# A change to a kernel

A Trainium2 kernel in raw Bass. Each change is traced through the code before it is run; then its result is given, and at the end why.

## The inputs

From the reference program:

~~~python
kernel_name = 'mk_flamingo_gated_d1_seqx_r8_4f330a'
~~~

The reference program's inputs, by name, type and shape:

~~~text
x: float32 [4, 256, 256]
ctx_1024: float32 [4, 64, 128]
mask_BxS2_bf1: bool [4, 64]
g_xattn: float32 [1]
g_ffn: float32 [1]
L0_xattn_Wq: float32 [256, 2048]
L0_xattn_Wk: float32 [128, 1024]
L0_xattn_Wv: float32 [128, 1024]
L0_xattn_Wo: float32 [2048, 256]
L0_ffn_gate_w: float32 [4, 256]
L0_ffn_w1: float32 [4, 512, 256]
L0_ffn_w3: float32 [4, 512, 256]
L0_ffn_w2: float32 [4, 256, 512]
L0_ffn_sw1: float32 [256, 256]
L0_ffn_sw3: float32 [256, 256]
L0_ffn_sw2: float32 [256, 256]
~~~

## The kernel

This version passes the check below. Parts that the changes do not touch are left out, as marked.

~~~python
import math
from contextlib import ExitStack
import concourse.bass as bass
from concourse import mybir
F32 = mybir.dt.float32
F32R = mybir.dt.float32r
BF16 = mybir.dt.bfloat16
I32 = mybir.dt.int32
U32 = mybir.dt.uint32
U8 = mybir.dt.uint8
ALU = mybir.AluOpType
ACT = mybir.ActivationFunctionType
AX = mybir.AxisListType
P = 128
NB, T, D = 4, 256, 256
S, DV = 64, 128
NH, NG, HD = 16, 8, 128
KD = D // P
NT = NB * T // P
TPB = T // P
NE, H, HS = 4, 512, 256
JE, JS = H // P, HS // P
NM = JS + NE * JE
SW = NH * S
KVQ = 2 * HD + 2 * D
UPC = 2 * KD * P
FFC = UPC + D
REG = 4 * SW * KD
# ... lines 29 to 35 stand in the diff
HALVES = [(0, 4), (4, 8)]
GROUPS = [(0, 6), (6, 8)]
def wait(eng, sem, n):
    if isinstance(n, int) and n <= 0:
        return
    eng.wait_ge(sem, n)
def build(nc, x, ctxT_kv0, mask, gates, kvq, wo, gwT, ffn, ident_c, before_c, out):
    with ExitStack() as ctx:
        def sb(name, shape, dt=F32):
            return ctx.enter_context(nc.sbuf_tensor(name, shape, dt))
        def sem(name):
            return ctx.enter_context(nc.semaphore(name))
        reg = sb("reg", [P, NB, REG], F32R)
        reg_at = nc.sbuf_base - NB * REG * 4
        def over(name, b, at, shape, dt):
            return nc.alloc_sbuf_tensor_at(name, shape, dt, offset=reg_at + (b * REG + at) * 4)
# ... lines 52 to 54 left out
        PT_hi = sb("PT_hi", [P, NG, P], F32R)
        PT_lo = sb("PT_lo", [P, NG, P], F32R)
        w_hi = sb("w_hi", [P, JS, FFC], F32R)
        w_lo = sb("w_lo", [P, JS, FFC], F32R)
# ... lines 59 to 65 stand in the diff
        bias = sb("bias", [P, NB * S], F32R)
        onerow = sb("onerow", [P, P], F32R)
        anyvalid = sb("anyvalid", [P, NB])
        tga = sb("tga", [P, NB])
# ... lines 70 to 73 left out
        stats = sb("stats", [P, NT * 6])
        mv = sb("mv", [P, NT * 2])
# ... lines 76 to 86 stand in the diff
        den = sb("den", [P, TPB, NH])
        rcp = sb("rcp", [P, TPB, NH])
        logits = sb("logits", [P, NT, NE])
        lmax = sb("lmax", [P, NT])
        lsub = sb("lsub", [P, NT, NE])
        lexp = sb("lexp", [P, NT, NE])
        lsum = sb("lsum", [P, NT])
        lrcp = sb("lrcp", [P, NT])
# ... lines 95 to 98 left out
        keep = sb("keep", [P, NT, NE])
        rest = sb("rest", [P, NT, NE])
        comb = sb("comb", [P, NT * NE])
        cres = sb("cres", [P, NT * NE])
        place = sb("place", [P, NT * NE], I32)
        slot = sb("slot", [P, NT * NE], I32)
# ... lines 105 to 111 stand in the diff
        ones16 = sb("ones16", [P, P], BF16)
        ones4 = sb("ones4", [P, NE])
# ... lines 114 to 124 left out
        wgt_tab = sb("wgt_tab", [P, NCOL])
# ... lines 126 to 128 left out
        VO_hi = reg[:, :, 4 * SW:6 * SW].rearrange("p b (g n) -> p b g n", g=NG)
        VO_lo = reg[:, :, 6 * SW:8 * SW].rearrange("p b (g n) -> p b g n", g=NG)
        WE = JE * FFC
        e_hi = reg[:, :, 0:WE]
        e_lo = reg[:, :, WE:2 * WE]
        SP = 2 * WE
        spot = over("spot", 0, SP, [P, NT * NE, P], BF16)
        s_hid = over("s_hid", 1, SP, [P, 2, HS], F32)
# ... lines 137 to 144 stand in the diff
        x_blk = probs[:, 0, :].rearrange("p (s n) -> p s n", s=4)
        y_blk = probs[:, 1, :].rearrange("p (s n) -> p s n", s=4)
        raw_kvq = raw
        raw_wo = probs[:, 0, :].rearrange("p (s n) -> p s n", s=2)
        VT = probs[:, 1, 0:2 * NB * S].rearrange("p (s n) -> p s n", s=2)
# ... lines 150 to 155 left out
        x2d = nc.dram_tensor("x2d", (NT * P, D), F32, kind="Internal").ap()
        bankP, bankQ, bankR, bankS = [ctx.enter_context(nc.psum_tensor(f"bank{c}", [P, 2, 512], F32)) for c in "PQRS"]
        scores_ps = [bankP, bankQ]
        up_ps = [bankP, bankQ]
# ... lines 160 to 168 stand in the diff
        kvq_ld = [sem(f"kvq_ld{i}") for i in range(2)]
        wo_ld = [sem(f"wo_ld{i}") for i in range(2)]
        ffn_ld = [sem(f"ffn_ld{i}") for i in range(RS)]
# ... lines 172 to 180 left out
        xn_ok, xt_ps, xt_hi, xt_lo = sem("xn_ok"), sem("xt_ps"), sem("xt_hi"), sem("xt_lo")
        sc_half, mx_half, sub_half, exp_half = sem("sc_half"), sem("mx_half"), sem("sub_half"), sem("exp_half")
        sc_ps, mx_ok, sub_ok, exp_ok = sem("sc_ps"), sem("mx_ok"), sem("sub_ok"), sem("exp_ok")
# ... lines 184 to 192 stand in the diff
        route, spot_ok, sel_ok, comb_ok, wpart = sem("route"), sem("spot_ok"), sem("sel_ok"), sem("comb_ok"), sem("wpart")
        selw_ok, tok_ps, wgt_ps, cnt_ps, list_ok = sem("selw_ok"), sem("tok_ps"), sem("wgt_ps"), sem("cnt_ps"), sem("list_ok")
        tokt_ok, wgt_ok, tok_ok = sem("tokt_ok"), sem("wgt_ok"), sem("tok_ok")
# ... lines 196 to 200 left out
        u_ps, h_silu, h_gate, h_ps, h_hi, h_lo, y_ps, y_ok, y_add = [sem(n) for n in (
            "u_ps", "h_silu", "h_gate", "h_ps", "h_hi", "h_lo", "y_ps", "y_ok", "y_add")]
        def split3(eng, acc, l_hi, l_lo, r_hi, r_lo, start, stop, **kw):
            eng.matmul(acc, l_hi, r_hi, start=start, stop=False, **kw)
            eng.matmul(acc, l_hi, r_lo, start=False, stop=False, **kw)
            return eng.matmul(acc, l_lo, r_hi, start=False, stop=stop, **kw)
        def by_head(ap):
            return ap.rearrange("p (h s) -> p h s", s=S)
        def xtile(n):
            return x_sb[:, bass.ds(n * D, D)]
        def cols(n):
            return slice(n * P, (n + 1) * P)
        block = ctx.enter_context(nc.Block())
        @block.sync
        def _(sp):
            def load_kvq(g, s):
                sp.wait_ge(kv_ps, g - 1)
                sp.wait_ge(wq_lo, g - 1)
                sp.dma_start(raw_kvq[:, s, :], kvq[bass.ds(g, 1), :, :].rearrange("g p n -> p (g n)")).then_inc(kvq_ld[s], 16)
            def load_wo(g, s):
# ... lines 221 to 231 stand in the diff
            sp.dma_start(raw_wo[:, 0, :], wo[0]).then_inc(wo_ld[0], 16)
            sp.dma_start(raw_wo[:, 1, :], wo[1]).then_inc(wo_ld[1], 16)
            sp.dma_start(mask_u8[:, :], mask).then_inc(const_ld, 16)
# ... lines 235 to 242 left out
            load_wo(3, 1)
            with sp.Fori(2, NG // 2) as it:
# ... lines 245 to 278 stand in the diff
            sp.wait_ge(base_st, 16 * NT)
            sp.wait_ge(y_add, 16 * NBLK)
        @block.tensor
        def _(pe):
# ... lines 283 to 328 left out
            def scores_half(n, hf):
# ... lines 330 to 337 left out
                return mm
            def scores(n):
                pe.wait_ge(xt_lo, n // TPB + 1)
# ... lines 341 to 365 stand in the diff
                for k in range(KD):
                    for i, half in enumerate((xT_hi, xT_lo)):
                        mm = pe.matmul(turn_ps[:, 0:2 * NE], half[:, k, cols(n)], gw[:, k, :], start=k + i == 0, stop=k + i == KD)
# ... lines 369 to 392 left out
            def places(h):
# ... lines 394 to 399 left out
                for t in range(t1 - 1):
                    a = max(t + 1, t0)
                    mm = pe.matmul(place_ps[:, a:t1, :], ones16[:, :], keep16[:, t, :].unsqueeze(1).to_broadcast([P, t1 - a, NE]),
                                   start=False, stop=t == t1 - 2, skip_group_check=True)
                mm.then_inc(place_done, 1)
                if h == 1:
                    for t in range(NT):
# ... lines 407 to 413 stand in the diff
                                       start=t + e + v0 == 0, stop=t == NT - 1, skip_group_check=True)
                mm.then_inc(done, 1)
# ... lines 416 to 444 left out
            def down_block(i, e):
                pe.wait_ge(h_lo, i + 1)
                wait(pe, y_ok, i)
                hi = e_hi[:, bass.ds(e, 1), :].rearrange("p a (j c) -> p (a j) c", c=FFC)
# ... lines 449 to 455 stand in the diff
            heads(0)
            with pe.Fori(1, NG // 2 - 1) as it:
# ... lines 458 to 472 left out
            scores_half(0, 1).then_inc(sc_ps, 1)
            turn_x(1)
# ... lines 475 to 545 stand in the diff
            shared_up(7)
            shared_turn(6)
            shared_down(6)
            turn_block(0)
# ... lines 550 to 564 stand in the diff
                    down_block(i - 2, e[i - 2])
            turn_hidden(NBLK - 1)
            down_block(NBLK - 2, e[NBLK - 2])
            down_block(NBLK - 1, e[NBLK - 1])
        @block.scalar
        def _(act):
# ... lines 571 to 597 left out
            def normal_x(b):
                wait(act, xt_ps, b)
                for n in range(b * TPB, (b + 1) * TPB):
                    act.activation(xn0[:, n % TPB, :], xtile(n), ACT.Identity, bias=mrneg[:, n:n + 1],
                                   scale=rstd[:, n:n + 1]).then_inc(xn_ok, 1)
            def split_x(b):
                act.wait_ge(xt_ps, b + 1)
                act.copy(xT_hi[:, :, b * TPB * P:(b + 1) * TPB * P].rearrange("p k (t n) -> p t k n", n=P),
                         turn_ps.rearrange("p (t k n) -> p t k n", t=TPB, k=KD)).then_inc(xt_hi, 1)
# ... lines 607 to 630 stand in the diff
                act.activation(s_hid[:, n % 2, :], su_ps[n % 2][:, 0:HS], ACT.Silu).then_inc(s_silu, 1)
            def shared_split(n):
                act.wait_ge(s_ps, n + 1)
                wait(act, s_dn, n - 1)
                act.copy(sT_hi[:, n % 2, :], sh_ps).then_inc(s_hi, 1)
            def shared_out(n):
                act.wait_ge(s_dn, n + 1)
                wait(act, xf_ok, n - 1)
                act.activation(s_y[:, n % 2, :], sd_ps, ACT.Copy, scale=tg[:, 1:2]).then_inc(s_out, 1)
# ... lines 640 to 651 left out
            def column_of(i):
                if i == 0:
                    act.wait_ge(list_ok, 1)
# ... lines 655 to 662 stand in the diff
            act.wait_ge(const_ld, 80)
            act.activation(tg[:, :], gates_sb[:, :], ACT.Tanh).then_inc(tg_ok, 1)
            act.copy(gw[:, :, 0:NE], gw_sb[:, :].rearrange("p (k e) -> p k e", k=KD)).then_inc(gwhi_ok, 1)
# ... lines 666 to 678 left out
            for hf, ready, done in ((0, sub_half, exp_half), (1, sub_ok, exp_ok)):
                act.wait_ge(ready, 1)
                act.activation(first_tile[:, hf, :], first_tile[:, hf, :], ACT.Exp, scale=SCALE).then_inc(done, 1)
                if hf == 0:
                    split_x(1)
# ... lines 684 to 758 stand in the diff
                    split_hidden(i - 1)
                if i + 1 < NBLK:
# ... lines 761 to 768 left out
        def _(dve):
# ... lines 770 to 811 left out
            def maximum(n):
                dve.wait_ge(sc_ps, n + 1)
                dve.tensor_reduce(mx[:, n % 2, :], by_head_ps(n), AX.X, ALU.max).then_inc(mx_ok, 1)
            def less_max(n):
                dve.wait_ge(mx_ok, n + 1)
                wait(dve, pt_ps, 2 * (n - 1))
                dve.tensor_tensor(by_head(probs[:, n % 2, :]), by_head_ps(n), mx[:, n % 2, :].unsqueeze(2).to_broadcast([P, NH, S]),
                                  ALU.subtract).then_inc(sub_ok, 1)
            def denominator(n):
                dve.wait_ge(exp_ok, n + 1)
                dve.tensor_reduce(den[:, n % 2, :], by_head(probs[:, n % 2, :]), AX.X, ALU.add).then_inc(den_ok, 1)
            def reciprocal(n):
                dve.wait_ge(den_ok, n + 1)
                wait(dve, p_ok, n - 1)
                dve.reciprocal(rcp[:, n % 2, :], den[:, n % 2, :]).then_inc(rcp_ok, 1)
            def finish_x(h):
                t0, t1 = HALVES[h]
                dve.wait_ge(st1, t1)
                for n in range(t0, t1):
                    dve.bn_aggr(mv[:, n * 2:n * 2 + 2], stats[:, n * 6:n * 6 + 6]).then_inc(mv_ok, 1)
                dve.wait_ge(mv_ok, t1)
# ... lines 833 to 848 stand in the diff
            def aggregate(n):
                dve.wait_ge(st2, n + 1)
                dve.bn_aggr(mv2[:, n * 2:n * 2 + 2], stats2[:, n * 6:n * 6 + 6]).then_inc(mv2_ok, 1)
            def split_x2(n):
                dve.wait_ge(x2_hi, n + 1)
                dve.tensor_tensor(xT_lo[:, :, cols(n)], turn_ps[:, 0:D].rearrange("p (k n) -> p k n", k=KD),
                                  xT_hi[:, :, cols(n)].bitcast(F32), ALU.subtract).then_inc(x2_lo, 1)
            def read_logits(n):
                dve.wait_ge(lg_ps, n + 1)
                dve.tensor_reduce(logits[:, n, :], turn_ps[:, 0:2 * NE].rearrange("p (i e) -> p e i", i=2), AX.X, ALU.add).then_inc(lg_rd, 1)
            def shared_gate(n):
                dve.wait_ge(s_silu, n + 1)
                dve.tensor_tensor(s_hid[:, n % 2, :], su_ps[n % 2][:, HS:2 * HS], s_hid[:, n % 2, :], ALU.mult).then_inc(s_gate, 1)
            def shared_split(n):
                dve.wait_ge(s_hi, n + 1)
# ... lines 864 to 870 stand in the diff
                dve.wait_ge(lg_rd, t1)
                dve.wait_ge(made_ok, 2)
                dve.tensor_reduce(lmax[:, t0:t1], lg, AX.X, ALU.max).then_inc(route, 1)
# ... lines 874 to 891 left out
                dve.wait_ge(wpart, h * 3 + 1)
                dve.tensor_tensor(rest[:, t0:t1, :], rest[:, t0:t1, :], from_end[:, t0:t1].unsqueeze(2).to_broadcast([P, nt, NE]),
                                  ALU.mult).then_inc(wpart, 1)
# ... lines 895 to 902 stand in the diff
                                  ALU.add).then_inc(route, 1)
# ... lines 904 to 948 stand in the diff
                dve.tensor_scalar(nblk[:, :], count_i[:, :], 7, None, ALU.logical_shift_right).then_inc(route, 1)
                dve.wait_ge(route, k + 2)
                dve.tensor_tensor_scan(blk_end[:, :], ones4[:, :], nblk[:, :], 0.0, ALU.mult, ALU.add).then_inc(route, 1)
# ... lines 952 to 970 left out
            def read_weights():
                dve.wait_ge(wgt_ps, 1)
                dve.tensor_reduce(wgt_tab[:, 0:NE * NJ].rearrange("p (e j) -> p e j", e=NE),
                                  tab_ps[:, :, 2:5, :].rearrange("p e v j -> p e j v"), AX.X, ALU.add).then_inc(wgt_ok, 1)
            def tokens_of(i):
                c = dve.value_load(col[0:1, i:i + 1], min_val=0, max_val=NCOL - 1)
                dve.tensor_copy(tok[:, i:i + 1], tok_tab[:, bass.ds(c, 1)]).then_inc(tok_ok, 1)
# ... lines 978 to 1031 left out
            dve.tensor_tensor(gw[:, :, NE:], gw_sb[:, :].rearrange("p (k e) -> p k e", k=KD), gw[:, :, 0:NE].bitcast(F32), ALU.subtract).then_inc(gwlo_ok, 1)
            less_max(1)
# ... lines 1034 to 1148 stand in the diff
            def split_wq(g, s):
                pool.wait_ge(wq_hi, g + 1)
                pool.tensor_tensor(w_lo[:, s, 0:2 * D], raw_kvq[:, s, 2 * HD:KVQ], w_hi[:, s, 0:2 * D].bitcast(F32),
                                   ALU.subtract).then_inc(wq_lo, 1)
            def finish_x(h):
# ... lines 1154 to 1157 left out
                pool.tensor_tensor(mrneg[:, t0:t1], mneg[:, t0:t1], rstd[:, t0:t1], ALU.mult).then_inc(mrneg_ok, 1)
            def normal_p(n):
# ... lines 1160 to 1196 stand in the diff
                                        in_offset=bass.IndirectOffsetOnAxis(ap=tok[:, i:i + 1], axis=0),
# ... lines 1198 to 1225 left out
            split_w(0)
            normal_p(0)
# ... lines 1228 to 1279 stand in the diff
    import concourse.bacc as bacc
# ... lines 1281 to 1302 left out
        "ffn": np.concatenate(tiles, axis=0),
# ... lines 1304 to 1316 left out
~~~

## The check

Each version is built for the chip and then run in the instruction-level simulator with its race detector on. The run must end, and the outputs must be finite and agree with the reference within bounds. A version can fail by a data race, a semaphore race, a deadlock, NaN or inf, wrong values, a read of memory that it has not written, or a refusal by the build. The simulator fills memory that was never written with NaN and refuses most reads of bytes that still belong to an earlier tile.

## Change 1, to the kernel above

~~~diff
--- before.py
+++ after.py
@@ -29,7 +29,7 @@
 NBLK = 2 * NT + NE - 1
 NJ = NT
 NCOL = NE * NJ + NE - 1
-RS = 2
+RS = 4
 SCALE = float(HD) ** -0.5
 EPS = 1e-5
 MASKED = 1e30
@@ -59,7 +59,7 @@
         raw = sb("raw", [P, RS, FFC])
         probs = sb("probs", [P, TPB, SW])
         xn0 = sb("xn0", [P, TPB, D])
-        xn2 = sb("xn2", [P, 4, D])
+        xn2 = sb("xn2", [P, 2, D])
         ident = sb("ident", [P, P])
         before = sb("before", [P, NE * NE])
         mask_u8 = sb("mask_u8", [P, NB * S], U8)
@@ -76,11 +76,12 @@
         stats2 = sb("stats2", [P, NT * 6])
         mv2 = sb("mv2", [P, NT * 2])
         vare = sb("vare", [P, NT])
-        vare2 = sb("vare2", [P, NT])
         rstd = sb("rstd", [P, NT])
         mneg = sb("mneg", [P, NT])
         mrneg = sb("mrneg", [P, NT])
         rstd2 = sb("rstd2", [P, NT])
+        mrneg2 = sb("mrneg2", [P, NT])
+        vare2 = sb("vare2", [P, NT])
         mhalf = sb("mhalf", [P, NT])
         euler = sb("euler", [P, NT * NE])
         mx = sb("mx", [P, TPB, NH])
@@ -105,7 +106,6 @@
         blk = sb("blk", [P, NT * NE], I32)
         hit = sb("hit", [P, NT * NE, NJ], BF16)
         val = sb("val", [P, NT * NE, 5], BF16)
-        sel = sb("sel", [P, NT * NE, 5, NJ], BF16)
         iota_j = sb("iota_j", [P, P])
         iota_i = sb("iota_i", [P, NBLK])
         earlier = sb("earlier", [P, P], BF16)
@@ -137,8 +137,9 @@
         s_y = over("s_y", 1, SP + 512, [P, 2, D], F32)
         sT_hi = over("sT_hi", 1, SP + 1024, [P, 2, HS], F32R)
         sT_lo = over("sT_lo", 1, SP + 1536, [P, 2, HS], F32R)
-        hT_hi = over("hT_hi", 2, SP, [P, 2, H], F32R)
-        hT_lo = over("hT_lo", 2, SP + 1024, [P, 2, H], F32R)
+        hT = over("hT", 2, SP, [P, 2, 2, H], F32R)
+        hT_hi, hT_lo = hT[:, :, 0, :], hT[:, :, 1, :]
+        sel = over("sel", 2, SP + 1024, [P, NT * NE, 5, NJ], BF16)
         gT_hi = over("gT_hi", 3, SP, [P, 2, KD * P], F32R)
         gT_lo = over("gT_lo", 3, SP + 512, [P, 2, KD * P], F32R)
         hid_f = over("hid_f", 3, SP + 1024, [P, 2, H], F32)
@@ -160,9 +161,10 @@
         su_ps = [bankP[:, 0, :], bankP[:, 1, :]]
         sh_ps, sd_ps = bankQ[:, 0, 0:HS], bankQ[:, 1, 0:D]
         turn_ps = bankS[:, 0, :]
-        pv_acc = bankS[:, 1, 0:D]
+        y_acc = bankS[:, 1, 0:D]
+        pv_acc = [bankP[:, 0, 0:D] if n == NT - 2 else y_acc for n in range(NT)]
         place_ps = bankR[:, 0, 0:NT * NE].rearrange("p (t e) -> p t e", e=NE)
-        count_ps = bankR[:, 0, 64:64 + NE]
+        count_ps = bankS[:, 0, 0:NE]
         tab_ps = bankR[:, 1, 0:NE * 5 * NJ].rearrange("p (e v j) -> p e v j", e=NE, v=5)
         hid_ps = [bankR[:, 0, :], bankR[:, 1, :]]
         ctx_ld, x_ld, const_ld = sem("ctx_ld"), sem("x_ld"), sem("const_ld")
@@ -184,9 +186,9 @@
         den_ok, rcp_ok, p_ok = sem("den_ok"), sem("rcp_ok"), sem("p_ok")
         pt_ps, pt_hi, pt_lo = sem("pt_ps"), sem("pt_hi"), sem("pt_lo")
         pv_ps, x1_ok, st2, mv2_ok = sem("pv_ps"), sem("x1_ok"), sem("st2"), sem("mv2_ok")
-        vare2_ok, rstd2_ok, xn2_ok = sem("vare2_ok"), sem("rstd2_ok"), sem("xn2_ok")
+        vare2_ok, rstd2_ok, mrneg2_ok, xn2_ok = sem("vare2_ok"), sem("rstd2_ok"), sem("mrneg2_ok"), sem("xn2_ok")
         x2_ps, x2_hi, x2_lo = sem("x2_ps"), sem("x2_hi"), sem("x2_lo")
-        x2_st = [sem(f"x2_st{i}") for i in range(4)]
+        x2_st = [sem(f"x2_st{i}") for i in range(2)]
         wf_hi, wf_lo = sem("wf_hi"), sem("wf_lo")
         lg_ps, lg_rd = sem("lg_ps"), sem("lg_rd")
         lsub_ok, lexp_ok, keep_ok, place_done = sem("lsub_ok"), sem("lexp_ok"), sem("keep_ok"), sem("place_done")
@@ -221,11 +223,13 @@
                 sp.wait_ge(vo_ps, (g - 1) * 2)
                 sp.dma_start(raw_wo[:, s, :], wo[bass.ds(g, 1), :, :].rearrange("g p n -> p (g n)")).then_inc(wo_ld[s], 16)
             def load_ffn(m):
-                wait(sp, wf_lo, m - RS + 1)
-                sp.dma_start(raw[:, m % RS, :], ffn[m]).then_inc(ffn_ld[m % RS], 16)
+                if m >= RS:
+                    sp.wait_ge(wf_lo, m - RS + 1)
+                s = (m + 2) % RS
+                sp.dma_start(raw[:, s, :], ffn[m]).then_inc(ffn_ld[s], 16)
             def store_x2(n):
                 sp.wait_ge(xn2_ok, n + 1)
-                sp.dma_start(x2d[cols(n), :], xn2[:, n % 4, :]).then_inc(x2_st[n % 4], 16)
+                sp.dma_start(x2d[cols(n), :], xn2[:, n % 2, :]).then_inc(x2_st[n % 2], 16)
             sp.dma_start(ctx_kv0[:, :], ctxT_kv0).then_inc(ctx_ld, 16)
             sp.dma_start(raw_kvq[:, 0, 2 * HD:], kvq[0, :, 2 * HD:]).then_inc(kvq_ld[0], 16)
             sp.dma_start(raw_kvq[:, 1, :], kvq[1]).then_inc(kvq_ld[1], 16)
@@ -245,34 +249,18 @@
                 for s in range(2):
                     load_kvq(it * 2 + s, s)
                     load_wo(it * 2 + s, s)
+            load_ffn(0)
+            load_ffn(1)
             sp.wait_ge(wq_lo, NG)
             sp.wait_ge(kv_ps, NG)
-            load_ffn(0)
-            load_ffn(1)
-            load_ffn(2)
-            load_ffn(3)
+            for m in range(2, 6):
+                load_ffn(m)
             store_x2(0)
-            load_ffn(4)
-            load_ffn(5)
-            store_x2(1)
-            load_ffn(6)
-            load_ffn(7)
-            store_x2(2)
-            load_ffn(8)
-            load_ffn(9)
-            store_x2(3)
-            load_ffn(10)
-            store_x2(4)
-            load_ffn(11)
-            load_ffn(12)
-            store_x2(5)
-            load_ffn(13)
-            load_ffn(14)
-            store_x2(6)
-            load_ffn(15)
+            for n in range(1, 7):
+                load_ffn(2 * n + 4)
+                store_x2(n)
+                load_ffn(2 * n + 5)
             store_x2(7)
-            load_ffn(16)
-            load_ffn(17)
             for n in range(NT):
                 sp.wait_ge(xf_ok, n + 1)
                 sp.dma_start(out[cols(n), :], xtile(n)).then_inc(base_st, 16)
@@ -341,25 +329,36 @@
                 wait(pe, sub_ok, n - 1)
                 scores_half(n, 0)
                 scores_half(n, 1).then_inc(sc_ps, 1)
-            def turn_p(n):
-                pe.wait_ge(p_ok, n + 1)
+            def turn_p(n, q):
+                if q == 0:
+                    pe.wait_ge(p_ok, n + 1)
+                for g in range(NG // 2):
+                    c = (q * NG // 2 + g) * P
+                    mm = pe.transpose(bankR[:, q, g * P:(g + 1) * P], probs[:, n % 2, c:c + P], ident[:, :])
+                mm.then_inc(pt_ps, 1)
+            def attend(n, q):
+                if q == 0:
+                    wait(pe, x1_ok, min(n, NT - 2))
+                    if n == NT - 2:
+                        pe.wait_ge(sub_ok, NT - 1)
+                pe.wait_ge(pt_lo, n * 2 + q + 1)
+                for g in range(q * NG // 2, (q + 1) * NG // 2):
+                    mm = split3(pe, pv_acc[n], PT_hi[:, g, :], PT_lo[:, g, :], VO_hi[:, n // TPB, g, :], VO_lo[:, n // TPB, g, :],
+                                g == 0, g == NG - 1)
+                if q == 1:
+                    mm.then_inc(pv_ps, 1)
+            def attend_and_turn(n):
                 for q in range(2):
-                    for g in range(NG // 2):
-                        c = (q * NG // 2 + g) * P
-                        mm = pe.transpose(bankR[:, q, g * P:(g + 1) * P], probs[:, n % 2, c:c + P], ident[:, :])
-                    mm.then_inc(pt_ps, 1)
-            def attend(n):
-                for q in range(2):
-                    pe.wait_ge(pt_lo, n * 2 + q + 1)
-                    for g in range(q * NG // 2, (q + 1) * NG // 2):
-                        mm = split3(pe, pv_acc, PT_hi[:, g, :], PT_lo[:, g, :], VO_hi[:, n // TPB, g, :], VO_lo[:, n // TPB, g, :],
-                                    g == 0, g == NG - 1)
-                mm.then_inc(pv_ps, 1)
+                    attend(n, q)
+                    if n + 1 < NT:
+                        turn_p(n + 1, q)
+                    if q == 0 and n >= 2:
+                        gate_logits(n - 2)
             def turn_x2(n):
                 pe.wait_ge(xn2_ok, n + 1)
                 wait(pe, lg_rd, n)
                 for k in range(KD):
-                    mm = pe.transpose(turn_ps[:, k * P:(k + 1) * P], xn2[:, n % 4, k * P:(k + 1) * P], ident[:, :])
+                    mm = pe.transpose(turn_ps[:, k * P:(k + 1) * P], xn2[:, n % 2, k * P:(k + 1) * P], ident[:, :])
                 mm.then_inc(x2_ps, 1)
             def gate_logits(n):
                 pe.wait_ge(x2_lo, n + 1)
@@ -407,7 +406,7 @@
                         mm = pe.matmul(count_ps, ones16[:, :], keep16[:, t, :], start=False, stop=t == NT - 1, skip_group_check=True)
                     mm.then_inc(cnt_ps, 1)
             def table(v0, v1, ready, done):
-                pe.wait_ge(ready, len(GROUPS))
+                pe.wait_ge(ready, 1)
                 for t in range(NT):
                     for e in range(NE):
                         mm = pe.matmul(tab_ps[:, e, v0:v1, :], spot[:, t * NE + e, :], sel[:, t * NE + e, v0:v1, :],
@@ -449,7 +448,7 @@
                 lo = e_lo[:, bass.ds(e, 1), :].rearrange("p a (j c) -> p (a j) c", c=FFC)
                 for j in range(JE):
                     o = slice(j * P, (j + 1) * P)
-                    mm = split3(pe, pv_acc, hT_hi[:, i % 2, o], hT_lo[:, i % 2, o], hi[:, j, UPC:FFC], lo[:, j, UPC:FFC],
+                    mm = split3(pe, y_acc, hT_hi[:, i % 2, o], hT_lo[:, i % 2, o], hi[:, j, UPC:FFC], lo[:, j, UPC:FFC],
                                 j == 0, j == JE - 1)
                 mm.then_inc(y_ps, 1)
             keys_values(0, 0, 0)
@@ -475,71 +474,53 @@
             scores(1)
             scores(2)
             pe.wait_ge(vo_lo, 2 * NG)
-            turn_p(0)
+            turn_p(0, 0)
+            turn_p(0, 1)
+            turn_x(2)
             scores(3)
-            turn_x(2)
-            attend(0)
-            turn_p(1)
+            attend_and_turn(0)
+            pe.wait_ge(xt_lo, 3)
+            turn_x(3)
             scores(4)
-            attend(1)
-            pe.wait_ge(xt_lo, 3)
+            attend_and_turn(1)
+            pe.wait_ge(xt_lo, 4)
             turn_x2(0)
-            turn_p(2)
             pe.wait_ge(gwlo_ok, 1)
-            gate_logits(0)
-            scores(5)
-            pe.wait_ge(lg_rd, 1)
-            turn_x(3)
-            attend(2)
-            pe.wait_ge(xt_lo, 4)
-            turn_x2(1)
-            turn_p(3)
-            gate_logits(1)
-            scores(6)
-            attend(3)
-            turn_x2(2)
-            turn_p(4)
-            gate_logits(2)
-            scores(7)
-            attend(4)
-            turn_x2(3)
-            turn_p(5)
-            gate_logits(3)
-            attend(5)
+            for n in range(2, 5):
+                scores(n + 3)
+                attend_and_turn(n)
+                turn_x2(n - 1)
+            attend_and_turn(5)
             turn_x2(4)
-            turn_p(6)
-            gate_logits(4)
-            attend(6)
+            attend_and_turn(6)
             turn_x2(5)
+            attend_and_turn(7)
+            turn_x2(6)
             pe.wait_ge(wf_lo, JS)
             pe.wait_ge(sub_ok, NT)
+            pe.wait_ge(x1_ok, NT - 1)
             shared_up(0)
-            turn_p(7)
-            gate_logits(5)
+            gate_logits(6)
             shared_up(1)
             shared_turn(0)
-            attend(7)
-            turn_x2(6)
+            places(0)
+            turn_x2(7)
             shared_down(0)
-            gate_logits(6)
+            gate_logits(7)
             shared_up(2)
             shared_turn(1)
-            turn_x2(7)
             shared_down(1)
-            places(0)
-            gate_logits(7)
+            places(1)
             shared_up(3)
             shared_turn(2)
             shared_down(2)
-            places(1)
             shared_up(4)
+            table(0, 2, sel_ok, tok_ps)
             shared_turn(3)
             shared_down(3)
-            table(0, 2, sel_ok, tok_ps)
             shared_up(5)
             shared_turn(4)
             shared_down(4)
-            table(2, 5, selw_ok, wgt_ps)
             shared_up(6)
             shared_turn(5)
             shared_down(5)
@@ -550,15 +531,20 @@
             shared_turn(7)
             shared_down(7)
             e = [expert_of(0)]
-            pe.wait_ge(wf_lo, NM)
+            pe.wait_ge(wf_lo, NM - JE)
             pe.wait_ge(s_out, NT)
-            pe.wait_ge(wgt_ok, 1)
             for i in range(NBLK):
                 if i + 1 < NBLK:
                     e.append(expert_of(i + 1))
+                if i == NJ:
+                    pe.wait_ge(wf_lo, NM)
                 up_block(i, e[i])
+                if i == 2:
+                    pe.wait_ge(wgt_ok, 1)
                 if i > 0:
                     turn_hidden(i - 1)
+                if i == 1:
+                    table(2, 5, selw_ok, wgt_ps)
                 if i + 1 < NBLK:
                     turn_block(i + 1)
                 if i > 1:
@@ -607,24 +593,30 @@
             def exponent(n):
                 act.wait_ge(sub_ok, n + 1)
                 act.activation(probs[:, n % 2, :], probs[:, n % 2, :], ACT.Exp, scale=SCALE).then_inc(exp_ok, 1)
-            def split_p(n):
-                for q in range(2):
-                    act.wait_ge(pt_ps, n * 2 + q + 1)
-                    act.copy(PT_hi[:, q * NG // 2:(q + 1) * NG // 2, :],
-                             bankR[:, q, :].rearrange("p (g n) -> p g n", n=P)).then_inc(pt_hi, 1)
+            def split_p(n, q):
+                act.wait_ge(pt_ps, n * 2 + q + 1)
+                act.copy(PT_hi[:, q * NG // 2:(q + 1) * NG // 2, :],
+                         bankR[:, q, :].rearrange("p (g n) -> p g n", n=P)).then_inc(pt_hi, 1)
+            def normal_x2(n):
+                act.wait_ge(mrneg2_ok, n + 1)
+                if n >= 2:
+                    act.wait_ge(x2_ps, n - 1)
+                    act.wait_ge(x2_st[n % 2], 16 * (n // 2))
+                act.activation(xn2[:, n % 2, :], xtile(n), ACT.Identity, bias=mrneg2[:, n:n + 1], scale=rstd2[:, n:n + 1]).then_inc(xn2_ok, 1)
             def split_x2(n):
                 act.wait_ge(x2_ps, n + 1)
                 act.copy(xT_hi[:, :, cols(n)], turn_ps[:, 0:D].rearrange("p (k n) -> p k n", k=KD)).then_inc(x2_hi, 1)
             def split_w(m):
-                act.wait_ge(ffn_ld[m % RS], (m // RS + 1) * 16)
+                s = (m + 2) % RS
+                act.wait_ge(ffn_ld[s], (m // RS + 1) * 16)
                 if m < JS:
                     act.wait_ge(a_ps, 2 * NG)
                     to = w_hi[:, m, :]
                 else:
                     e, j = divmod(m - JS, JE)
-                    act.wait_ge(pv_ps, (e + 1) * TPB)
+                    act.wait_ge(sc_ps, (e + 1) * TPB)
                     to = e_hi[:, e, j * FFC:(j + 1) * FFC]
-                act.copy(to, raw[:, m % RS, :]).then_inc(wf_hi, 1)
+                act.copy(to, raw[:, s, :]).then_inc(wf_hi, 1)
             def shared_silu(n):
                 act.wait_ge(s_up, n + 1)
                 wait(act, s_ps, n - 1)
@@ -655,8 +647,10 @@
                 return act.value_load(col[0:1, i:i + 1], min_val=0, max_val=NCOL - 1)
             def out_block(i, c):
                 act.wait_ge(y_ps, i + 1)
+                if i == 0:
+                    act.wait_ge(wgt_ok, 1)
                 wait(act, y_add, 16 * (i - 3))
-                act.activation(y_blk[:, i % 4, :], pv_acc, ACT.Copy, scale=wgt_tab[:, bass.ds(c, 1)]).then_inc(y_ok, 1)
+                act.activation(y_blk[:, i % 4, :], y_acc, ACT.Copy, scale=wgt_tab[:, bass.ds(c, 1)]).then_inc(y_ok, 1)
             split_wq(0, 0, 0)
             split_k(0, 0)
             heads(0)
@@ -684,75 +678,59 @@
             split_w(1)
             exponent(1)
             act.wait_ge(mrneg_ok, 2)
-            split_p(0)
             normal_x(2)
+            split_p(0, 0)
+            split_p(0, 1)
             split_x(2)
             exponent(2)
-            split_p(1)
+            normal_x(3)
+            split_w(2)
+            split_p(1, 0)
+            split_p(1, 1)
+            split_x(3)
             exponent(3)
-            split_x2(0)
-            split_p(2)
-            normal_x(3)
-            split_x(3)
-            exponent(4)
-            split_w(2)
-            split_x2(1)
             split_w(3)
-            split_p(3)
-            exponent(5)
-            split_w(4)
-            split_x2(2)
-            split_w(5)
-            split_p(4)
-            exponent(6)
-            split_w(6)
-            split_x2(3)
-            split_w(7)
-            split_p(5)
-            exponent(7)
-            split_w(8)
+            normal_x2(0)
+            split_p(2, 0)
+            for n in range(2, 6):
+                split_p(n, 1)
+                split_x2(n - 2)
+                exponent(n + 2)
+                split_w(2 * n)
+                normal_x2(n - 1)
+                split_w(2 * n + 1)
+                split_p(n + 1, 0)
+            split_p(6, 1)
             split_x2(4)
-            split_w(9)
-            split_p(6)
+            split_w(12)
+            normal_x2(5)
+            split_w(13)
+            split_p(7, 0)
+            split_p(7, 1)
             split_x2(5)
+            normal_x2(6)
+            split_w(14)
+            split_x2(6)
             shared_silu(0)
-            split_w(10)
-            split_p(7)
-            split_w(11)
+            normal_x2(7)
+            split_w(15)
             shared_silu(1)
             shared_split(0)
-            split_w(12)
-            split_x2(6)
+            split_x2(7)
+            shared_silu(2)
             shared_out(0)
-            split_w(13)
-            shared_silu(2)
             shared_split(1)
-            split_x2(7)
-            shared_out(1)
-            split_w(14)
-            shared_silu(3)
-            shared_split(2)
-            shared_out(2)
-            split_w(15)
-            shared_silu(4)
-            shared_split(3)
-            shared_out(3)
             split_w(16)
-            shared_silu(5)
-            shared_split(4)
-            shared_out(4)
+            for n in range(3, NT):
+                shared_silu(n)
+                shared_out(n - 2)
+                shared_split(n - 1)
             split_w(17)
-            shared_silu(6)
-            shared_split(5)
-            shared_out(5)
-            shared_silu(7)
-            shared_split(6)
-            shared_out(6)
+            shared_out(NT - 2)
             split_block(0)
-            shared_split(7)
-            shared_out(7)
+            shared_split(NT - 1)
+            shared_out(NT - 1)
             c = [column_of(0)]
-            act.wait_ge(wgt_ok, 1)
             for i in range(NBLK):
                 silu_block(i)
                 if i > 0:
@@ -833,16 +811,15 @@
                 by_tile = mv[:, :].rearrange("p (t c) -> p t c", c=2)[:, t0:t1, :]
                 dve.tensor_scalar(mneg[:, t0:t1], by_tile[:, :, 0], -1.0, None, ALU.mult)
                 dve.tensor_scalar(vare[:, t0:t1], by_tile[:, :, 1], EPS, None, ALU.add).then_inc(vare_ok, 1)
-            def split_p(n):
-                for q in range(2):
-                    dve.wait_ge(pt_hi, n * 2 + q + 1)
-                    o = slice(q * NG // 2, (q + 1) * NG // 2)
-                    dve.tensor_tensor(PT_lo[:, o, :], bankR[:, q, :].rearrange("p (g n) -> p g n", n=P),
-                                      PT_hi[:, o, :].bitcast(F32), ALU.subtract).then_inc(pt_lo, 1)
+            def split_p(n, q):
+                dve.wait_ge(pt_hi, n * 2 + q + 1)
+                o = slice(q * NG // 2, (q + 1) * NG // 2)
+                dve.tensor_tensor(PT_lo[:, o, :], bankR[:, q, :].rearrange("p (g n) -> p g n", n=P),
+                                  PT_hi[:, o, :].bitcast(F32), ALU.subtract).then_inc(pt_lo, 1)
             def add_attention(n):
                 dve.wait_ge(pv_ps, n + 1)
                 b = n // TPB
-                dve.scalar_tensor_tensor(xtile(n), pv_acc, tga[:, b:b + 1], xtile(n), ALU.mult, ALU.add).then_inc(x1_ok, 1)
+                dve.scalar_tensor_tensor(xtile(n), pv_acc[n], tga[:, b:b + 1], xtile(n), ALU.mult, ALU.add).then_inc(x1_ok, 1)
             def statistics(n):
                 dve.wait_ge(x1_ok, n + 1)
                 dve.bn_stats(stats2[:, n * 6:n * 6 + 6], xtile(n)).then_inc(st2, 1)
@@ -864,7 +841,7 @@
                 dve.tensor_tensor(sT_lo[:, n % 2, :], sh_ps, sT_hi[:, n % 2, :].bitcast(F32), ALU.subtract).then_inc(s_lo, 1)
             def choose(h):
                 t0, t1 = GROUPS[h]
-                k, nt = h * 11, t1 - t0
+                k, nt = h * 6, t1 - t0
                 lg = logits[:, t0:t1, :]
                 def pairs(ap):
                     return ap[:, t0:t1, :].rearrange("p t (e j) -> p t e j", e=NE)
@@ -895,8 +872,7 @@
             def settle(h):
                 t0, t1 = GROUPS[h]
                 a, z = t0 * NE, t1 * NE
-                n = z - a
-                k = h * 11 + 6
+                k = 12 + h * 3
                 dve.wait_ge(place_done, h + 1)
                 dve.wait_ge(wpart, h * 3 + 3)
                 dve.tensor_tensor(place[:, a:z].rearrange("p (t e) -> p t e", e=NE), place_ps[:, t0:t1, :], rest[:, t0:t1, :],
@@ -904,45 +880,46 @@
                 dve.wait_ge(route, k + 1)
                 dve.tensor_scalar(slot[:, a:z], place[:, a:z], P - 1, None, ALU.bitwise_and).then_inc(route, 1)
                 dve.tensor_scalar(blk[:, a:z], place[:, a:z], 7, None, ALU.logical_shift_right).then_inc(route, 1)
-                dve.wait_ge(route, k + 2)
-                dve.tensor_tensor(spot[:, a:z, :], iota_j[:, :].unsqueeze(1).to_broadcast([P, n, P]),
-                                  slot[:, a:z].unsqueeze(2).to_broadcast([P, n, P]), ALU.is_equal).then_inc(route, 1)
-                dve.wait_ge(route, k + 3)
-                dve.tensor_tensor(hit[:, a:z, :], iota_j[:, 0:NJ].unsqueeze(1).to_broadcast([P, n, NJ]),
-                                  blk[:, a:z].unsqueeze(2).to_broadcast([P, n, NJ]), ALU.is_equal).then_inc(route, 1)
-                dve.wait_ge(route, k + 5)
-                dve.tensor_tensor(sel[:, a:z, 0:2, :], hit[:, a:z, :].unsqueeze(2).to_broadcast([P, n, 2, NJ]),
-                                  val[:, a:z, 0:2].unsqueeze(3).to_broadcast([P, n, 2, NJ]), ALU.mult).then_inc(sel_ok, 1)
-            def weigh(h):
-                t0, t1 = GROUPS[h]
+            def spots(t0, t1):
                 a, z = t0 * NE, t1 * NE
-                n = z - a
-                k = 6 + h * 5
-                dve.wait_ge(lexp_ok, h + 1)
-                dve.tensor_reduce(lsum[:, t0:t1], lexp[:, t0:t1, :], AX.X, ALU.add).then_inc(wpart, 1)
+                dve.wait_ge(route, 12 + (3 if t1 <= GROUPS[0][1] else 6))
+                dve.tensor_tensor(spot[:, a:z, :], iota_j[:, :].unsqueeze(1).to_broadcast([P, z - a, P]),
+                                  slot[:, a:z].unsqueeze(2).to_broadcast([P, z - a, P]), ALU.is_equal).then_inc(spot_ok, 1)
+            def select():
+                n = NT * NE
+                dve.wait_ge(route, 18)
+                dve.tensor_tensor(hit[:, :, :], iota_j[:, 0:NJ].unsqueeze(1).to_broadcast([P, n, NJ]),
+                                  blk[:, :].unsqueeze(2).to_broadcast([P, n, NJ]), ALU.is_equal).then_inc(route, 1)
+                dve.wait_ge(route, 19)
+                dve.wait_ge(spot_ok, 4)
+                dve.tensor_tensor(sel[:, :, 0:2, :], hit[:, :, :].unsqueeze(2).to_broadcast([P, n, 2, NJ]),
+                                  val[:, :, 0:2].unsqueeze(3).to_broadcast([P, n, 2, NJ]), ALU.mult).then_inc(sel_ok, 1)
+            def weigh():
+                n = NT * NE
+                k = 6
+                dve.wait_ge(lexp_ok, 1)
+                dve.tensor_reduce(lsum[:, :], lexp[:, :, :], AX.X, ALU.add).then_inc(wpart, 1)
                 dve.wait_ge(wpart, k + 1)
-                dve.reciprocal(lrcp[:, t0:t1], lsum[:, t0:t1]).then_inc(wpart, 1)
+                dve.reciprocal(lrcp[:, :], lsum[:, :]).then_inc(wpart, 1)
                 dve.wait_ge(wpart, k + 2)
-                dve.tensor_tensor(lexp[:, t0:t1, :], lexp[:, t0:t1, :], lrcp[:, t0:t1].unsqueeze(2).to_broadcast([P, nt_of(h), NE]),
+                dve.tensor_tensor(lexp[:, :, :], lexp[:, :, :], lrcp[:, :].unsqueeze(2).to_broadcast([P, NT, NE]),
                                   ALU.mult).then_inc(wpart, 1)
                 dve.wait_ge(wpart, k + 3)
-                dve.tensor_tensor(comb[:, a:z].rearrange("p (t e) -> p t e", e=NE), lexp[:, t0:t1, :], keep[:, t0:t1, :],
+                dve.tensor_tensor(comb[:, :].rearrange("p (t e) -> p t e", e=NE), lexp[:, :, :], keep[:, :, :],
                                   ALU.mult).then_inc(wpart, 1)
                 dve.wait_ge(wpart, k + 4)
-                dve.tensor_copy(val[:, a:z, 2], comb[:, a:z]).then_inc(wpart, 1)
+                dve.tensor_copy(val[:, :, 2], comb[:, :]).then_inc(wpart, 1)
                 dve.wait_ge(wpart, k + 5)
-                dve.tensor_tensor(cres[:, a:z], comb[:, a:z], val[:, a:z, 2], ALU.subtract).then_inc(comb_ok, 1)
-                dve.wait_ge(comb_ok, h * 3 + 1)
-                dve.tensor_copy(val[:, a:z, 3], cres[:, a:z]).then_inc(comb_ok, 1)
-                dve.wait_ge(comb_ok, h * 3 + 2)
-                dve.tensor_tensor(val[:, a:z, 4], cres[:, a:z], val[:, a:z, 3], ALU.subtract).then_inc(comb_ok, 1)
-                dve.wait_ge(comb_ok, h * 3 + 3)
-                dve.tensor_tensor(sel[:, a:z, 2:5, :], hit[:, a:z, :].unsqueeze(2).to_broadcast([P, n, 3, NJ]),
-                                  val[:, a:z, 2:5].unsqueeze(3).to_broadcast([P, n, 3, NJ]), ALU.mult).then_inc(selw_ok, 1)
-            def nt_of(h):
-                return GROUPS[h][1] - GROUPS[h][0]
+                dve.tensor_tensor(cres[:, :], comb[:, :], val[:, :, 2], ALU.subtract).then_inc(comb_ok, 1)
+                dve.wait_ge(comb_ok, 1)
+                dve.tensor_copy(val[:, :, 3], cres[:, :]).then_inc(comb_ok, 1)
+                dve.wait_ge(comb_ok, 2)
+                dve.tensor_tensor(val[:, :, 4], cres[:, :], val[:, :, 3], ALU.subtract).then_inc(comb_ok, 1)
+                dve.wait_ge(comb_ok, 3)
+                dve.tensor_tensor(sel[:, :, 2:5, :], hit[:, :, :].unsqueeze(2).to_broadcast([P, n, 3, NJ]),
+                                  val[:, :, 2:5].unsqueeze(3).to_broadcast([P, n, 3, NJ]), ALU.mult).then_inc(selw_ok, 1)
             def list_blocks():
-                k = 22
+                k = 19
                 dve.wait_ge(cnt_ps, 1)
                 dve.tensor_scalar(count_i[:, :], count_ps, float(P - 1), None, ALU.add).then_inc(route, 1)
                 dve.wait_ge(route, k + 1)
@@ -1034,115 +1011,100 @@
             maximum(2)
             denominator(1)
             reciprocal(1)
-            split_p(0)
             less_max(2)
+            split_p(0, 0)
+            split_p(0, 1)
+            split_x(2)
             maximum(3)
-            split_x(2)
             denominator(2)
+            reciprocal(2)
+            split_p(1, 0)
+            less_max(3)
+            split_p(1, 1)
+            split_x(3)
             add_attention(0)
-            reciprocal(2)
             statistics(0)
             aggregate(0)
-            split_p(1)
-            less_max(3)
             maximum(4)
             denominator(3)
-            add_attention(1)
             reciprocal(3)
-            statistics(1)
-            aggregate(1)
-            split_x2(0)
-            split_p(2)
-            read_logits(0)
-            less_max(4)
-            maximum(5)
-            split_x(3)
-            denominator(4)
-            add_attention(2)
-            reciprocal(4)
-            statistics(2)
-            aggregate(2)
-            split_x2(1)
-            split_p(3)
-            read_logits(1)
-            less_max(5)
-            maximum(6)
-            denominator(5)
-            add_attention(3)
-            reciprocal(5)
-            statistics(3)
-            aggregate(3)
-            split_x2(2)
-            split_p(4)
-            read_logits(2)
-            less_max(6)
-            maximum(7)
-            denominator(6)
-            add_attention(4)
-            reciprocal(6)
-            statistics(4)
-            aggregate(4)
-            split_x2(3)
-            split_p(5)
-            read_logits(3)
-            less_max(7)
-            denominator(7)
-            reciprocal(7)
+            split_p(2, 0)
+            for n in range(2, 6):
+                less_max(n + 2)
+                split_p(n, 1)
+                split_x2(n - 2)
+                add_attention(n - 1)
+                statistics(n - 1)
+                aggregate(n - 1)
+                if n + 3 < NT:
+                    maximum(n + 3)
+                denominator(n + 2)
+                reciprocal(n + 2)
+                split_p(n + 1, 0)
+                read_logits(n - 2)
+            split_p(6, 1)
+            split_x2(4)
             add_attention(5)
             statistics(5)
             aggregate(5)
-            split_x2(4)
-            split_p(6)
+            split_p(7, 0)
             read_logits(4)
+            split_p(7, 1)
+            split_x2(5)
             add_attention(6)
             statistics(6)
             aggregate(6)
-            split_x2(5)
-            shared_gate(0)
-            split_p(7)
             read_logits(5)
-            shared_gate(1)
-            shared_split(0)
-            choose(0)
             add_attention(7)
             statistics(7)
             aggregate(7)
             split_x2(6)
+            shared_gate(0)
+            choose(0)
             read_logits(6)
+            shared_gate(1)
+            shared_split(0)
+            split_x2(7)
+            settle(0)
+            spots(0, 2)
+            read_logits(7)
+            choose(1)
             shared_gate(2)
             shared_split(1)
-            settle(0)
-            split_x2(7)
-            read_logits(7)
+            spots(2, 4)
+            settle(1)
+            spots(6, 8)
             shared_gate(3)
             shared_split(2)
-            choose(1)
-            weigh(0)
+            spots(4, 6)
+            select()
             shared_gate(4)
             shared_split(3)
-            settle(1)
             list_blocks()
+            read_tokens()
+            tokens_of(0)
             shared_gate(5)
             shared_split(4)
-            read_tokens()
-            for i in range(3):
+            for i in range(1, 4):
                 tokens_of(i)
-            weigh(1)
             shared_gate(6)
             shared_split(5)
-            read_weights()
             shared_gate(7)
             shared_split(6)
             split_block(0)
             shared_split(7)
             for i in range(NBLK):
                 gate_block(i)
+                if i == 0:
+                    weigh()
                 if i > 0:
                     split_hidden(i - 1)
+                if i == 1:
+                    read_weights()
                 if i + 1 < NBLK:
                     split_block(i + 1)
-                if i + 3 < NBLK:
-                    tokens_of(i + 3)
+                if i + 4 < NBLK:
+                    tokens_of(i + 4)
             split_hidden(NBLK - 1)
         @block.gpsimd
         def _(pool):
@@ -1160,37 +1122,33 @@
                 pool.wait_ge(rcp_ok, n + 1)
                 pool.tensor_tensor(by_head(probs[:, n % 2, :]), by_head(probs[:, n % 2, :]),
                                    rcp[:, n % 2, :].unsqueeze(2).to_broadcast([P, NH, S]), ALU.mult).then_inc(p_ok, 1)
-            def normal_x2(n):
+            def scale_x2(n):
                 pool.wait_ge(mv2_ok, n + 1)
                 pool.tensor_scalar(vare2[:, n:n + 1], mv2[:, n * 2 + 1:n * 2 + 2], EPS, None, ALU.add).then_inc(vare2_ok, 1)
                 pool.wait_ge(vare2_ok, n + 1)
                 pool.tensor_tensor(rstd2[:, n:n + 1], vare2[:, n:n + 1], mhalf[:, n:n + 1], ALU.pow).then_inc(rstd2_ok, 1)
                 pool.wait_ge(rstd2_ok, n + 1)
-                if n >= 4:
-                    pool.wait_ge(x2_ps, n - 3)
-                    pool.wait_ge(x2_st[n % 4], 16)
-                pool.tensor_scalar(xn2[:, n % 4, :], xtile(n), mv2[:, n * 2:n * 2 + 1], rstd2[:, n:n + 1],
-                                   ALU.subtract, ALU.mult).then_inc(xn2_ok, 1)
+                pool.tensor_scalar(mrneg2[:, n:n + 1], mv2[:, n * 2:n * 2 + 1], -1.0, rstd2[:, n:n + 1], ALU.mult, ALU.mult).then_inc(mrneg2_ok, 1)
             def split_w(m):
                 pool.wait_ge(wf_hi, m + 1)
                 if m < JS:
                     lo, hi = w_lo[:, m, :], w_hi[:, m, :]
                 else:
                     e, j = divmod(m - JS, JE)
+                    pool.wait_ge(pv_ps, (e + 1) * TPB)
                     lo, hi = (w[:, e, j * FFC:(j + 1) * FFC] for w in (e_lo, e_hi))
-                pool.tensor_tensor(lo, raw[:, m % RS, :], hi.bitcast(F32), ALU.subtract).then_inc(wf_lo, 1)
-            def raise_e(h):
-                t0, t1 = GROUPS[h]
-                pool.wait_ge(lsub_ok, h + 1)
-                pool.tensor_tensor(lexp[:, t0:t1, :], euler[:, t0 * NE:t1 * NE].rearrange("p (t e) -> p t e", e=NE),
-                                   lsub[:, t0:t1, :], ALU.pow).then_inc(lexp_ok, 1)
+                pool.tensor_tensor(lo, raw[:, (m + 2) % RS, :], hi.bitcast(F32), ALU.subtract).then_inc(wf_lo, 1)
+            def raise_e():
+                pool.wait_ge(lsub_ok, len(GROUPS))
+                pool.tensor_tensor(lexp[:, :, :], euler[:, :].rearrange("p (t e) -> p t e", e=NE),
+                                   lsub[:, :, :], ALU.pow).then_inc(lexp_ok, 1)
             def add_shared(n):
                 pool.wait_ge(s_out, n + 1)
                 pool.tensor_tensor(xtile(n), xtile(n), s_y[:, n % 2, :], ALU.add).then_inc(xf_ok, 1)
             def gather(i):
                 if i == 0:
-                    for s in range(4):
-                        pool.wait_ge(x2_st[s], 32)
+                    for s in range(2):
+                        pool.wait_ge(x2_st[s], 64)
                 pool.wait_ge(tok_ok, i + 1)
                 wait(pool, g_ps, i - 3)
                 pool.indirect_dma_start(out=x_blk[:, i % 4, :], out_offset=None, in_=x2d[:, :],
@@ -1228,52 +1186,38 @@
             split_w(1)
             normal_p(1)
             normal_p(2)
-            normal_x2(0)
+            scale_x2(0)
             normal_p(3)
-            normal_x2(1)
-            normal_p(4)
-            split_w(2)
-            normal_x2(2)
-            split_w(3)
-            normal_p(5)
-            split_w(4)
-            normal_x2(3)
-            split_w(5)
-            normal_p(6)
-            split_w(6)
-            normal_x2(4)
-            split_w(7)
-            normal_p(7)
-            split_w(8)
-            normal_x2(5)
-            split_w(9)
-            normal_x2(6)
+            for n in range(2, 6):
+                split_w(2 * n - 2)
+                scale_x2(n - 1)
+                split_w(2 * n - 1)
+                normal_p(n + 2)
             split_w(10)
+            scale_x2(5)
             split_w(11)
-            normal_x2(7)
-            raise_e(0)
+            scale_x2(6)
             split_w(12)
+            scale_x2(7)
+            split_w(13)
             add_shared(0)
-            split_w(13)
             add_shared(1)
-            raise_e(1)
-            split_w(14)
+            for i in range(4):
+                gather(i)
             add_shared(2)
-            split_w(15)
             add_shared(3)
-            split_w(16)
+            raise_e()
             add_shared(4)
-            gather(0)
-            gather(1)
-            gather(2)
-            split_w(17)
             add_shared(5)
             add_shared(6)
             add_shared(7)
+            gather(4)
+            for m in range(NM - JE, NM):
+                split_w(m)
             for i in range(NBLK):
-                if i + 3 < NBLK:
-                    gather(i + 3)
                 scatter(i)
+                if i + 5 < NBLK:
+                    gather(i + 5)
 def kernel(x, ctx_1024, mask_BxS2_bf1, g_xattn, g_ffn, L0_xattn_Wq, L0_xattn_Wk, L0_xattn_Wv, L0_xattn_Wo,
            L0_ffn_gate_w, L0_ffn_w1, L0_ffn_w3, L0_ffn_w2, L0_ffn_sw1, L0_ffn_sw3, L0_ffn_sw2):
     import numpy as np
~~~

### Trace

1. Hunks in order.
- `RS` goes 2 to 4, so `raw` has 4 slots and `ffn_ld` 4 semaphores. `xn2` drops to 2 slots. `mrneg2` is new.
- `sel` moves to region b=2 at `SP + 1024`. `hT_hi/hT_lo` interleave in one `hT`.
- `pv_acc` becomes a list, with tile 6 in bankP 0. `count_ps` moves to bankS 0. Semaphore `mrneg2_ok` is added and `x2_st` shrinks to 2.
- sync: `load_ffn` uses slot `(m + 2) % RS`, and loads and stores are reordered.
- tensor: `turn_p`/`attend` are split by q, `table` waits for 1, the call order is new, and the wf_lo wait is split at `i == NJ`.
- scalar: `normal_x2` arrives, `split_w` waits on `sc_ps`, order new.
- vector: route bases in `choose`, `settle` and `list_blocks` change; `spots` and `select` are new; `weigh` handles all tiles; order new.
- gpsimd: `scale_x2`, a single `raise_e`, `pv_ps` wait in `split_w`, order new.

2. Space. `raw` +6144 bytes, `xn2` -2048, `sel` -2560, `mrneg2` +32: net +1568 bytes per partition. Several allocations are in omitted lines, so no total can be formed. Growth is small.

3. Ring slots. m=0,1 use slots 2,3, m=2,3 use slots 0,1, m=4 slot 2, m=17 slot 3. `raw_kvq` uses slots 0 and 1 only, and m=2 stands behind `sp.wait_ge(wq_lo, NG)` and `sp.wait_ge(kv_ps, NG)`. Load m=4 waits wf_lo 1, which is m=0 fully split. `split_w(6)` waits `ffn_ld[0]` at 32, the second load on that slot. Values agree.

4. Does `sel` collide with `hT`? SP = 6144 and `hT` takes 2048 floats, so slot 1 starts at SP+1024, on top of `sel` (640 floats). `hT` slot 1 is first written by `split_hidden(1)`, after `turn_hidden(1)` at i=2 on PE. `table(2, 5, ...)` is issued at i=1, and the Trainium skill (TensorE page) states that matmuls complete in program order. Closed. The first `sel` write follows `add_attention(7)`, so VO of b=2 is dead by then.

5. Weights over A and VO. `e_hi` covers floats 0..3071, inside A (0..4095), and scalar waits `sc_ps` at (e+1)*2. `e_lo` covers 3072..6143 and reaches VO_hi, and gpsimd waits `pv_ps` at (e+1)*2. Both match the last readers.

6. PSUM. `attend(6, 0)` writes bankP 0 after `pe.wait_ge(sub_ok, NT - 1)`, so `less_max(6)` has read it. `shared_up(0)` follows `x1_ok` 7. `turn_p(n + 1, q)` reuses bankR q after `attend(n, q)` waited for `pt_lo`. These hold.

7. `count_ps` now sits at `turn_ps[:, 0:4]`, and its matmuls keep `start=False`. `gate_logits(7)`, issued before `places(1)`, starts at `k + i == 0` and sets the bits of columns 0..7. By the Trainium skill (PSUM page) a matmul without `first_mm` adds where the bit is set, so counts would come out as count plus a logit. After `+ (P - 1)` and a shift by 7 this alters a block count only near a multiple of 128. It is a real defect, with possibly no visible effect on these inputs.

8. Pipeline head, checked for a cycle. DVE `less_max(3)` needs pt_ps 4. PE gives that in `attend_and_turn(0)` after pt_lo 2 and p_ok 2, and DVE has issued `split_p(0, 1)` and `reciprocal(1)` before. `split_x(3)` needs `turn_x(3)`, which needs xn_ok 8 from `normal_x(3)`, which waits xt_ps 3. `scores(4)` needs sub_ok 3. No cycle.

9. Middle trip, n=4. Scalar `split_w(8)` needs load 8, wf_lo 5. gpsimd `split_w(4)` ran in its n=3 trip. `split_w(9)` needs `store_x2(2)` issued and wf_lo 6, which `split_w(5)` gives. gpsimd `split_w(6)` needs pv_ps 4, which PE's n=3 trip gives. The trip flows.

10. Route semaphore in the passing code. `choose(h)` had `k = h * 11`, and `settle(h)` had `k = h * 11 + 6` with five increments (place, slot, blk, spot, hit), while `list_blocks` had 22. So `choose` contributes 6 per call and `settle` 5. Part of `choose` is in omitted lines, but all three bases agree on 6.

11. New route increments: `settle` keeps place, slot and blk, which is 3, since spot moved to `spot_ok` and hit to `select`. New bases: `choose` `k = h * 6`, `settle` `k = 12 + h * 3`, `select` waits 18 then 19, `list_blocks` `k = 19`. The totals 12 + 6 + 1 = 19 are right. The bases of `settle` assume that both `choose` calls come before `settle(0)`.

12. Is that the issued order on vector? The new list reads `choose(0)`, `read_logits(6)`, `shared_gate(1)`, `shared_split(0)`, `split_x2(7)`, `settle(0)`, `spots(0, 2)`, `read_logits(7)`, `choose(1)`. So `settle(0)` comes between the two.

13. By hand: after `choose(0)` route is 6. `settle(0)` has k = 12. It waits place_done 1, which `places(0)` gives once `choose(0)` has supplied the kept set, and wpart 3. The place add makes route 7. Next comes `dve.wait_ge(route, k + 1)`, that is route >= 13. The missing increments are those of `choose(1)` and the later part of `settle(0)`, all behind this wait in the same vector stream. No printed scalar, gpsimd or tensor line increments route.

14. Could omitted lines supply six more before this point? They are unchanged from a version where `settle(0)` waited for 7 right after its own increment and `choose(1)` counted from 11. A surplus of six would have left those waits ordering nothing. The evidence points to 7 against 13.

15. Consequence: vector stops in `settle(0)`. `read_logits(7)` never runs, so `choose(1)` is not reached and `places(1)` on PE has no second kept set. `sel_ok`, `tok_ok` and the gathers never come, and sync stays short of `y_add`.

16. Remaining places. `weigh` waits lexp_ok 1 from the single `raise_e`, with wpart base 6 after three per `choose`: consistent. Expert 3 cannot start before block 8, as the other experts hold at least 1024 of the 2048 assignments, so the late `wf_lo, NM` wait at `i == NJ` is enough.

17. Weighing: the route wait in `settle(0)` is met on every schedule, and before the count accumulation of step 7, which belongs to `places(1)` and is never reached. The forecast is a hang of the vector engine at route 7 while it waits for 13.

Verdict before the run: it deadlocks (chance of passing: 4 in 100).

### Result

The version deadlocked.

~~~text
DeadlockException: Deadlock detected!
simulate(): machine quiescent with 10 timeline(s) still parked — deadlock:
  Core 0: DVE waits for an instruction of its own.
  The program has branches, so an instruction said to be still to come may never run.
  Core 0: DVE is stuck at I-5262 (TensorScalarPtr, kernel.py:881): route (Sem174) is 7 and must be >= 13. DVE I-5262 (TensorScalarPtr, kernel.py:881) would add 1, but DVE is stuck at it; 19 more instructions would add to it.
  Core 0: ACT is stuck at I-4244 (EventSemaphore, just before kernel.py:623): s_up (Sem187) is 3 and must be >= 4. PE I-1008 (Matmult, kernel.py:208) would add 1, but comes 29 instructions after I-977, where PE is stuck; 4 more instructions would add to it.
  Core 0: SP is stuck at I-179 (DMACopy, kernel.py:266): xf_ok (Sem195) is 1 and must be >= 2. PL I-5920 (TensorTensor, kernel.py:1147) would add 1, but PL is stuck at it; 6 more instructions would add to it.
  Core 0: PL is stuck at I-5920 (TensorTensor, kernel.py:1147): s_out (Sem194) is 1 and must be >= 2. ACT I-4247 (Activation, kernel.py:631) would add 1, but comes 2 instructions after I-4244, where ACT is stuck; 6 more instructions would add to it.
  Core 0: PE is stuck at I-977 (EventS
~~~

## Trying a fix

Steps 11 to 13 found this fault: DVE is stuck at I-5262 with route at 7 and >= 13 demanded; the message breaks off at PE. Every base must follow the issued order, giving 9 for `choose(1)`. `spots(0, 2)` repeats the slip with 15. Step 7's leftover logit in `count_ps` also needs a fresh start.

~~~diff
--- before.py
+++ after.py
@@ -404,5 +404,5 @@
                 if h == 1:
                     for t in range(NT):
-                        mm = pe.matmul(count_ps, ones16[:, :], keep16[:, t, :], start=False, stop=t == NT - 1, skip_group_check=True)
+                        mm = pe.matmul(count_ps, ones16[:, :], keep16[:, t, :], start=t == 0, stop=t == NT - 1, skip_group_check=True)
                     mm.then_inc(cnt_ps, 1)
             def table(v0, v1, ready, done):
@@ -842,5 +842,5 @@
             def choose(h):
                 t0, t1 = GROUPS[h]
-                k, nt = h * 6, t1 - t0
+                k, nt = h * 9, t1 - t0
                 lg = logits[:, t0:t1, :]
                 def pairs(ap):
@@ -873,5 +873,5 @@
                 t0, t1 = GROUPS[h]
                 a, z = t0 * NE, t1 * NE
-                k = 12 + h * 3
+                k = h * 9 + 6
                 dve.wait_ge(place_done, h + 1)
                 dve.wait_ge(wpart, h * 3 + 3)
@@ -883,5 +883,5 @@
             def spots(t0, t1):
                 a, z = t0 * NE, t1 * NE
-                dve.wait_ge(route, 12 + (3 if t1 <= GROUPS[0][1] else 6))
+                dve.wait_ge(route, 9 if t1 <= GROUPS[0][1] else 18)
                 dve.tensor_tensor(spot[:, a:z, :], iota_j[:, :].unsqueeze(1).to_broadcast([P, z - a, P]),
                                   slot[:, a:z].unsqueeze(2).to_broadcast([P, z - a, P]), ALU.is_equal).then_inc(spot_ok, 1)
~~~

The route totals become 6, 9, 15 and 18 in issued order, and the 18 and 19 in `select` and the base in `list_blocks` already fit. Starting the count at `t == 0` clears only bits of bankS 0, whose logits `choose(1)` needs read beforehand. The risk is what the stop hid: left-out lines of `choose`, the order of gathers and late expert splits, or a race on memory that `sel` shares with `hT`. Chance of passing: 84 in 100.

The patched version passed the check.

The pass confirms that bases 0, 6, 9 and 15, in the issued order, let the vector stream finish; the patched version was not run on a chip. The patch cures the stall without changing the order of calls or giving up any part of the change. The hunk `start=t == 0` was not tested alone, so the pass does not prove that it was needed. That no left-out line of `places` clears the count is likely, not shown.

## Why change 1 failed

The code decides it: a wait for a total that only later instructions of the same in-order stream can supply holds for ever. Before the change, `h * 11` and `h * 11 + 6` numbered `choose` and `settle` in the order of their calls. A chip would hang too: the Trainium skill (hang-debugging page) lists an unsatisfiable semaphore wait as a cause of hangs, and its VectorE queue is strict FIFO.

The trace in hindsight. The forecast of the trace was right, and steps 11 to 13 decided it. Step 10 took the 6 of `choose` partly from omitted lines, by way of the old bases; the count at which the failing run stopped confirms it and settles the doubt of step 14. The failing run stopped before `places(1)` and could not test the suspicion of step 7. The patched version starts the count afresh with `start=t == 0`, so its pass does not show whether the leftover logit would have moved a block count on these inputs.

To carry over. When one semaphore numbers the steps of several helper functions, recompute every base from the order in which the engine's stream calls them, not from a grouping by function. Check that each wait's value can be supplied by instructions before it or by another engine, and that the count cannot reach it before the steps that the wait is meant for: a base too high, as in `settle(0)`, hangs, and a base too low, such as the 6 of `choose(1)` once `settle(0)` has brought route to 9, leaves the steps that its waits are meant for unordered.
